# A change to a kernel

A Trainium2 kernel in raw Bass. Each change is traced through the code before it is run; then its result is given, and at the end why.

## The inputs

From the reference program:

~~~python
kernel_name = 'mk_cond_seq_d2_seqx_r2_331cf4'
~~~

The reference program's inputs, by name, type and shape:

~~~text
x: float32 [4, 1024, 512]
cond_1024: float32 [4, 512]
L0_cond_ln_g: float32 [512]
L0_cond_ln_b: float32 [512]
L0_cond_Wg: float32 [512, 512]
L0_cond_bg: float32 [512]
L0_cond_Wb: float32 [512, 512]
L0_cond_bb: float32 [512]
L0_cond_Wqkv: float32 [1536, 512]
L0_cond_bqkv: float32 [1536]
L0_cond_Wp: float32 [512, 512]
L0_cond_bp: float32 [512]
L0_cond_W1: float32 [2048, 512]
L0_cond_b1: float32 [2048]
L0_cond_W2: float32 [512, 2048]
L0_cond_b2: float32 [512]
L1_cond_g1: float32 [512]
L1_cond_w_ada1: float32 [1024, 512]
L1_cond_b_ada1: float32 [1024]
L1_cond_w_qkv: float32 [1536, 512]
L1_cond_b_qkv: float32 [1536]
L1_cond_w_proj: float32 [512, 512]
L1_cond_b_proj: float32 [512]
L1_cond_g2: float32 [512]
L1_cond_w_ada2: float32 [1024, 512]
L1_cond_b_ada2: float32 [1024]
L1_cond_w_fc1: float32 [2048, 512]
L1_cond_b_fc1: float32 [2048]
L1_cond_w_fc2: float32 [512, 2048]
L1_cond_b_fc2: float32 [512]
~~~

## The kernel

This version passes the check below. Parts that the changes do not touch are left out, as marked.

~~~python
from contextlib import ExitStack
from itertools import islice
import concourse.bass as bass
from concourse import mybir
FP32, BF16, F32R = mybir.dt.float32, mybir.dt.bfloat16, mybir.dt.float32r
ALU = mybir.AluOpType
ACT = mybir.ActivationFunctionType
AX = mybir.AxisListType
P = 128
B, T, D = 4, 1024, 512
H, HD = 16, 32
FF = 2048
TT = T // P
KC = D // P
FC = FF // P
HALF = 512
NJ = 4
# ... lines 18 to 24 stand in the diff
           ("fc1", KC, FF), ("fc2", FC, D)]
W_AT = {name: i for i, (name, _, _) in enumerate(TERNARY)}
PIECES = [(i, a, max(1, 2048 // n), n) for i, (_, k, n) in enumerate(TERNARY) for a in range(0, k, max(1, 2048 // n))]
class Chain:
    def __init__(self, eng, sem, start=0, total=None):
        self.eng, self.sem, self.start, self.total, self.n = eng, sem, start, total, 0
    def mark(self, ins):
        self.n += 1
        return ins.then_inc(self.sem, 1)
    def wait(self):
        self.eng.wait_ge(self.sem, self.start + self.n)
    def wait_alone(self):
        self.wait()
        self.eng.sem_inc(self.sem, 1)
        self.n += 1
    def close(self):
        assert self.n == self.total, f"{self.n} instructions are marked, {self.total} stated"
class Semaphores:
    def __init__(self, nc):
        self.nc, self.all = nc, []
    def new(self, name):
        self.all.append(self.nc.alloc_semaphore(name))
        return self.all[-1]
    def clear(self):
        self.nc.clear_and_free_semaphores(self.all)
        self.nc.all_engine_barrier()
def identity(pool, tile, sem):
    pool.memset(tile, 0.0).then_inc(sem, 1)
    pool.wait_ge(sem, 1)
    pool.affine_select(out=tile, in_=tile, compare_op=ALU.not_equal, fill=1.0, base=0,
# ... lines 55 to 57 left out
def prepare(nc, ins, mods, wq, dws):
    ctx, sems = ExitStack(), Semaphores(nc)
    with ctx:
        sb = lambda n, s, d: ctx.enter_context(nc.sbuf_tensor(n, s, d))
        sem = lambda n: sems.new(n)
# ... lines 63 to 78 left out
        part = sb("p_part", [P, len(PIECES)], FP32)
        inv = sb("p_inv", [P, len(TERNARY)], FP32)
        ps = ctx.enter_context(nc.psum_tensor("p_ps", [P, 8, HALF], FP32))
# ... lines 82 to 92 left out
        with nc.Block() as block:
            @block.sync
            def _(sp):
# ... lines 96 to 99 left out
                for dst, src in small:
                    sp.dma_start(dst, src).then_inc(s_small, 16)
# ... lines 102 to 111 left out
            def _(pool):
# ... lines 113 to 120 left out
            def _(pe):
                pe.wait_ge(s_small, 16 * 10)
                pe.wait_ge(s_wgb, 32)
                for i in range(2):
                    for k in range(KC):
                        mm = pe.matmul(ps[0:B, i, :], cT[:, k, :], wgb[:, i, k, :], start=k == 0, stop=k == KC - 1)
                mm.then_inc(s_gb, 1)
                pe.wait_ge(s_id, 2)
                pe.wait_ge(s_cq, 1)
                for k in range(KC):
                    mm = pe.transpose(ps[:, 2, k * B:(k + 1) * B], cq[:, k * P:(k + 1) * P], ident4[:, :])
                mm.then_inc(s_cT, 1)
                pe.wait_ge(s_one, 1)
                for i in range(len(TERNARY)):
# ... lines 135 to 138 left out
                    for g in of[i]:
                        pe.wait_ge(s_sumA if g % 2 else s_sumD, g // 2 + 1)
                        mm = pe.matmul(total(i), ones[:, :], part[:, g:g + 1], start=g == of[i][0], stop=g == of[i][-1])
                    mm.then_inc(s_tot, 1)
                    if 1 <= i <= 2:
                        pe.wait_ge(s_cqT, 1)
                        for j in range(2):
                            for g in of[i - 1]:
                                pe.wait_ge(s_tern, g + 1)
                                _, a, k, n = PIECES[g]
                                for m in range(k):
                                    mm = pe.matmul(ps[0:B, 2 + 2 * i + j, :], cqT[:, a + m, :],
                                                   tern(g)[:, m * n + j * D:m * n + (j + 1) * D],
                                                   start=a + m == 0, stop=a + m == KC - 1)
                        mm.then_inc(s_emb, 1)
            @block.scalar
            def _(act):
                for i in range(len(TERNARY) + 1):
                    for g in of[i] if i < len(TERNARY) else []:
                        if g % 2:
# ... lines 159 to 161 left out
                            act.activation(junk[:, 0:PIECES[g][2] * PIECES[g][3]], flat(g), ACT.Abs,
                                           accum_out=part[:, g:g + 1]).then_inc(s_sumA, 1)
# ... lines 164 to 168 left out
            def _(dve):
# ... lines 170 to 182 left out
                dve.tensor_scalar(cq[:, :], cq[:, :], MAGIC, None, ALU.subtract).then_inc(s_cq, 1)
# ... lines 184 to 194 left out
                def sums(i):
                    for g in of[i]:
                        dve.wait_ge(s_win[g], 16)
                        if g % 2 == 0:
                            dve.tensor_reduce(part[:, g:g + 1], flat(g), AX.X, ALU.add, apply_absolute_value=True).then_inc(s_sumD, 1)
# ... lines 200 to 204 left out
                def ternary(i):
                    for g in of[i]:
# ... lines 207 to 211 left out
                        ch.mark(dve.tensor_scalar(tern(g), flat(g), MAGIC, 1.0, ALU.subtract, ALU.min))
# ... lines 213 to 223 left out
                    if i < len(TERNARY):
                        sums(i)
                    if 2 <= i <= 3:
                        emb(i - 2)
                    if i:
                        ternary(i - 1)
# ... lines 230 to 242 stand in the diff
        sb = lambda n, s, d: ctx.enter_context(nc.sbuf_tensor(name + n, s, d))
        sem = lambda n: sems.new(name + n)
        self.scale, self.out_scale, self.ident = scale, out_scale, ident
        self.qh, self.ql, self.kh, self.kl = stage
        self.staged, self.values, self.tok = staged, values, tok
        self.st = ps[:, 0:4, :]
        self.mx = [ps[:, 4, :], ps[:, 5, :]]
        self.ot = [ps[:, 6, :], ps[:, 7, :]]
        self.mt_ps = ps[0:2 * TT, 7, 256:256 + P]
# ... lines 252 to 269 stand in the diff
        self.s_mx = sem("mx")
        self.s_mxr = sem("mxr")
        self.s_neg, self.s_mhi, self.s_mlo = sem("neg_ok"), sem("mhi"), sem("mlo")
        self.s_mt = sem("mt")
# ... lines 274 to 288 stand in the diff
        def fill(ap, value):
            ch.mark(pool.memset(ap, value))
            ch.wait()
# ... lines 292 to 312 stand in the diff
        act.sem_inc(self.s_exp, self.EXP_CREDIT)
        act.sem_inc(self.s_ots, 1)
# ... lines 315 to 321 stand in the diff
            ok = (lambda kk: 0 <= 4 * i + kk < H) if known else (lambda kk: True)
            head(i, k, H * b + n, ok, 5 if known and n == H else STEPS)
        call(0, 0, True)
        with eng.Fori(0, NQ - 1) as i:
            for k in range(1, NJ + 1):
# ... lines 327 to 352 stand in the diff
                sp.wait_ge(part, 4 * NQ * b + 4 * (row + 1))
        sp.wait_ge(self.s_st, STEPS * (N - NJ + 1) + self.ST_CREDIT)
        r = slice(HD * j, HD * j + HD)
        for dst, at, src in ((self.q, 0, self.qh), (self.q, 1, self.qh), (self.q, 2, self.ql),
                             (self.k, 0, self.kh), (self.k, 1, self.kl), (self.k, 2, self.kh)):
            sp.dma_start(dst[j][HD * at:HD * at + HD, :].bitcast(FP32),
# ... lines 359 to 363 left out
    def first_loads(self, sp, b):
        for j in range(3):
            self.load(sp, b, H * b + j, 0, j)
    def run_sp(self, sp, b, late):
        self.load_m(sp, H * b, 0)
        def head(i, k, N, ok, steps):
            if ok(k + 3):
                self.load(sp, b, N + 3, i + (k + 3) // NJ, (k + 3) % NJ)
            elif ok(k + 2):
                for j in range(NJ):
                    sp.wait_ge(self.s_load[j], self.LD * NQ * (b + 1))
                late()
# ... lines 376 to 412 stand in the diff
            pe.wait_ge(self.s_load[j], self.LD * (round_ + 1))
        pe.wait_ge(self.s_mxr, CHUNKS * N + c + 1)
        t, half = c // 2, c % 2
        pe.matmul(self.mx[c % 2], self.q[j][0:96, t * P:(t + 1) * P],
                  self.k[j][0:96, half * HALF:(half + 1) * HALF], start=True, stop=True).then_inc(self.s_mx, 1)
    def m_transpose(self, pe, N):
        pe.wait_ge(self.s_mlo, N + 1)
        pe.transpose(self.mt_ps, self.mh[:, :].bitcast(FP32), self.ident).then_inc(self.s_mt, 1)
    def scores(self, pe, N, j, s, round_):
        pe.wait_ge(self.s_exp, STEPS * N + s + 1)
        if s == 0:
            pe.wait_ge(self.s_m[j], 16 * (round_ + 1))
        u, i = divmod(s, 4)
        for r in range(2):
            kt = 2 * i + r
# ... lines 428 to 454 stand in the diff
            mm = pe.matmul(self.ot[u][:, t * (HD + 1):(t + 1) * (HD + 1)], self.ots[:, u, t * P:(t + 1) * P],
                           self.fold[:, :], start=True, stop=True)
        mm.then_inc(self.s_otr, 1)
    def prelude_pe(self, pe, b, g):
        for c in (2 * g, 2 * g + 1):
            self.max_chunk(pe, H * b + c // CHUNKS, c // CHUNKS, c % CHUNKS, NQ * b)
    def run_pe(self, pe, b):
        def head(i, k, N, ok, steps):
            for s in range(steps):
                if ok(k):
                    self.scores(pe, N, k % NJ, s, NQ * b + i + k // NJ)
                a = 1 if s < 2 else 2
# ... lines 467 to 474 stand in the diff
                if s == 4 and ok(k - 1):
# ... lines 476 to 531 stand in the diff
        dve.reduce_max(self.mxs[:, c:c + 1], self.mx[c % 2], axis=AX.X).then_inc(self.s_mxr, 1)
    def m_parts(self, dve, N):
        dve.wait_ge(self.s_mxr, CHUNKS * (N + 1) + 2)
        dve.tensor_reduce(self.neg[:, :], self.mxs[:, :].rearrange("p (t h) -> p t h", h=2), AX.X, ALU.max,
                          negate=True).then_inc(self.s_neg, 1)
        dve.wait_ge(self.s_neg, N + 1)
# ... lines 538 to 540 left out
        dve.tensor_tensor(self.mh[:, TT:2 * TT], self.neg[:, :], self.mh[:, 0:TT], ALU.subtract).then_inc(self.s_mlo, 1)
    def divide(self, dve, U, u, n):
        dve.wait_ge(self.s_otr, U + 1 + 2)
        o = self.ot[u][:, 0:4 * (HD + 1)].rearrange("p (t d) -> p t d", t=4)
        dve.reciprocal(self.rec[:, u, :].rearrange("p (t a) -> p t a", a=1), o[:, :, HD:HD + 1]).then_inc(self.s_rec, 1)
        dve.wait_ge(self.s_rec, U + 1)
        dve.scalar_tensor_tensor(self.tok[:, 4 * u:4 * u + 4, bass.ds(n * HD, HD)], o[:, :, 0:HD], self.out_scale,
                                 self.rec[:, u, :].rearrange("p (t a) -> p t a", a=1).broadcast_to([P, 4, HD]),
                                 ALU.mult, ALU.mult).then_inc(self.s_o, 1)
    def prelude_dve(self, dve, b, g):
        for c in (2 * g, 2 * g + 1):
            self.reduce_chunk(dve, H * b + c // CHUNKS, c % CHUNKS)
        if 2 * g + 2 == CHUNKS:
            self.m_parts(dve, H * b)
    def run_dve(self, dve, b, spare):
        def head(i, k, N, ok, steps):
            for s in range(steps):
                a = 1 if s < 2 else 2
                if ok(k + a):
                    for c in range(2):
# ... lines 561 to 571 stand in the diff
def layer0(nc, ins, mod, x_in, x_out, ss1, ident, ps):
    ctx, sems = ExitStack(), Semaphores(nc)
    with ctx:
        sb = lambda n, s, d: ctx.enter_context(nc.sbuf_tensor("a_" + n, s, d))
        sem = lambda n: sems.new("a_" + n)
        w = sb("w", [P, KC, 3 * D], FP32)
# ... lines 578 to 604 left out
        s_qk, s_hi, s_lo = sem("qk"), sem("hi"), sem("lo")
        s_vp, s_val = sem("vp"), sem("val")
# ... lines 607 to 609 left out
        UN = 2 * KC
        att = Attention(nc, ctx, sems, "a_", 1.0, float(D) ** -0.5, ident, stage, (s_hi, s_lo), xv, tok, ps)
# ... lines 612 to 617 left out
        def batches(eng, front, batch):
            front(0)
            with eng.Fori(0, B - 1) as b:
                batch(b, False)
            batch(B - 1, True)
        with nc.Block() as block:
            @block.sync
            def _(sp):
                def front(b):
                    sp.dma_start(xn, x_in[bass.ds(b * T, T), :].rearrange("(t p) d -> p t d", p=P)).then_inc(s_x, 16)
                    for i in range(2):
                        with nc.allow_non_contiguous_dma(reason="512 values a batch"):
                            sp.dma_start(mod_p[:, i, :], mod[bass.ds(b, 1), i, :].rearrange("a (k p) -> p (a k)", p=P)).then_inc(s_mod, 16)
                def first(b):
                    front(0)
                    for dst, src in ((w[:, :, :], ins["wqkvT"].rearrange("(k p) n -> p k n", p=P)),
                                     (bqk[:, :], ins["bqk"]), (bv[:, :], rows(ins["bv"], P))):
                        sp.dma_start(dst, src).then_inc(s_w, 16)
                def batch(b, last):
                    def late():
                        if not last:
                            front(b + 1)
                        sp.dma_start(h1, x_in[bass.ds(b * T, T), :].rearrange("(t p) d -> p t d", p=P)).then_inc(s_res, 16)
                        sp.dma_start(wp, ins["wpT"].rearrange("(k p) n -> p k n", p=P)).then_inc(s_late, 16)
                        sp.dma_start(mod_r.rearrange("p i d -> p (i d)"),
                                     mod[bass.ds(b, 1), :, :].rearrange("a i d -> a (i d)").broadcast_to([P, 2 * D])).then_inc(s_late, 16)
# ... lines 644 to 646 left out
                    for t in range(TT):
                        sp.wait_ge(s_x1, TT * b + t + 1 + 1)
                        sp.dma_start(x_out[bass.ds(b * T + t * P, P), :], h1[:, t, :]).then_inc(s_store, 16)
                sp.sem_inc(s_store, 16)
# ... lines 651 to 653 left out
            def _(pool):
                att.setup_pool(pool)
                def batch(b, last):
                    pool.wait_ge(s_val, TT * (b + 1))
# ... lines 658 to 664 left out
            def _(pe):
                def front(b, prior):
                    for n, (c, k) in enumerate(HALVES):
# ... lines 668 to 671 left out
                        for i in range(4):
                            mm = pe.transpose(ps[:, n, i * P:(i + 1) * P], xn[:, 4 * c + i, k * P:(k + 1) * P], ident)
                        mm.then_inc(s_tr, 1)
                def first(b):
                    front(0, None)
                    pe.wait_ge(s_w, 16 * 3)
                    pe.wait_ge(att.s_set, att.SET)
                    att.credits_pe(pe)
                def batch(b, last):
                    for v in range(2 * UN + TT):
# ... lines 682 to 685 left out
                        if o >= 2 * UN:
                            pe.wait_ge(s_val, TT * b + o - 2 * UN + 1)
                        elif o >= 0:
                            pe.wait_ge(s_lo, 2 * UN * b + o + 1)
                        for k in range(KC):
# ... lines 691 to 693 left out
                            else:
                                t = v - 2 * UN
                                lhs, rhs = hT_f[:, k, t * P:(t + 1) * P], w[:, k, 2 * D:3 * D]
                            mm = pe.matmul(ps[:, bank(v), :], lhs, rhs, start=k == 0, stop=k == KC - 1)
                        mm.then_inc(s_qk if v < 2 * UN else s_vp, 1)
                        if 0 <= v - PRE < att.PRELUDE:
                            att.prelude_pe(pe, b, v - PRE)
                        if v == MT:
                            att.m_transpose(pe, H * b)
                    pe.wait_ge(s_val, TT * (b + 1))
                    att.run_pe(pe, b)
                    pe.wait_ge(att.s_o, 2 * H * (b + 1) + 2)
                    for n, (c, k) in enumerate(HALVES):
                        for i in range(4):
                            mm = pe.transpose(ps[:, n, i * P:(i + 1) * P], tok[:, 4 * c + i, k * P:(k + 1) * P], ident)
                        mm.then_inc(s_op, 1)
# ... lines 710 to 712 left out
                    for t in range(TT):
                        for k in range(KC):
                            mm = pe.matmul(ps[:, t, :], oT[:, k, t * P:(t + 1) * P], wp[:, k, :],
                                           start=k == 0, stop=k == KC - 1)
                        mm.then_inc(s_y, 1)
                    if not last:
# ... lines 719 to 721 left out
            def _(act):
# ... lines 723 to 725 left out
                def modulate(b):
                    act.wait_ge(s_mod, 32 * (b + 1))
                    for n, (c, k) in enumerate(HALVES):
                        if k % 2 == 0:
                            act.wait_ge(s_tr, UN * b + n + 1)
                            act.activation(hT_f[:, k, c * HALF:(c + 1) * HALF], ps[:, n, :], ACT.Identity,
# ... lines 732 to 737 left out
                def batch(b, last):
                    for v, (m, c) in enumerate(UNITS):
                        act.wait_ge(s_qk, 2 * UN * b + v + 1)
                        if v == 2:
                            act.wait_ge(s_store, 16 * TT * b + 16)
                            act.wait_ge(s_ss, TT * b + 1)
                        hi = stage[0] if m < KC else stage[2]
# ... lines 745 to 751 stand in the diff
                            act.activation(oT[:, k, c * HALF:(c + 1) * HALF], ps[:, n, :], ACT.Copy).then_inc(s_opA, 1)
                    if not last:
                        roots(b + 1)
                    for t in range(TT):
                        act.wait_ge(s_var1, TT * b + t + 1)
                        act.activation(sd[1][:, t:t + 1], mv[1][:, t, 1:2], ACT.Sqrt, bias=LN_EPS).then_inc(s_sd1, 1)
                    if not last:
                        modulate(b + 1)
                    for t in range(TT):
                        act.wait_ge(s_x1, TT * b + t + 1 + 1)
                        act.activation(xv[:, t, :], h1[:, t, :], ACT.Square, accum_out=ss1[:, bass.ds(TT * b + t, 1)]).then_inc(s_ss, 1)
                act.sem_inc(s_ss, 1)
# ... lines 764 to 766 left out
            def _(dve):
# ... lines 768 to 777 left out
                def normalize(ch, b):
# ... lines 779 to 782 left out
                    for t in range(TT):
                        dve.tensor_scalar(xn[:, t, :], xn[:, t, :], mv[0][:, t, 0:1], rs[0][:, t:t + 1],
                                          ALU.subtract, ALU.mult).then_inc(s_z, 1)
                    ch.close()
                def modulate(b):
                    dve.wait_ge(s_mod, 32 * (b + 1))
                    for n, (c, k) in enumerate(HALVES):
                        if k % 2 == 1:
                            dve.wait_ge(s_tr, UN * b + n + 1)
                            dve.tensor_scalar(hT_f[:, k, c * HALF:(c + 1) * HALF], ps[:, n, :],
                                              mod_p[:, 0, k:k + 1], mod_p[:, 1, k:k + 1], ALU.mult, ALU.add).then_inc(s_trD, 1)
                def first(b):
                    att.credits_dve(dve)
                    dve.sem_inc(s_x1, 1)
# ... lines 797 to 804 left out
                def batch(b, last):
                    for v in range(2 * UN + TT):
                        if v < 2 * UN:
                            m, c = UNITS[v]
                            dve.wait_ge(s_hi, 2 * UN * b + v + 1)
                            hi, lo = stage[0:2] if m < KC else stage[2:4]
                            cols = slice(c * HALF, (c + 1) * HALF)
                            dve.scalar_tensor_tensor(lo[:, m % KC, cols], ps[:, bank(v), :], bqk[:, m:m + 1],
                                                     hi[:, m % KC, cols], ALU.add, ALU.subtract).then_inc(s_lo, 1)
                        else:
# ... lines 815 to 817 left out
                            dve.tensor_tensor(xv[:, t, :], ps[:, bank(v), :], bv[:, :], ALU.add).then_inc(s_val, 1)
# ... lines 819 to 834 left out
                    for n, (c, k) in enumerate(HALVES):
                        if k % 2 == 1:
                            dve.wait_ge(s_op, UN * b + n + 1)
                            dve.tensor_copy(oT[:, k, c * HALF:(c + 1) * HALF], ps[:, n, :]).then_inc(s_opD, 1)
# ... lines 839 to 841 left out
                    for t in range(TT + 2):
# ... lines 843 to 859 left out
                        if 1 <= t <= TT:
                            dve.wait_ge(s_var1, TT * b + t)
                            dve.tensor_scalar(xv[:, t - 1, :], h1[:, t - 1, :], mv[1][:, t - 1, 0:1], rs[1][:, t - 1:t],
                                              ALU.subtract, ALU.mult).then_inc(s_zt, 1)
# ... lines 864 to 871 left out
def layer1a(nc, ins, mod, wq, dws, x_in, x_out, ss1, ss2, ident, identb, ps):
    ctx, sems = ExitStack(), Semaphores(nc)
    with ctx:
        sb = lambda n, s, d: ctx.enter_context(nc.sbuf_tensor("b_" + n, s, d))
        sem = lambda n: sems.new("b_" + n)
# ... lines 877 to 907 left out
        s_hi, s_whole, s_lo, s_xb, s_ss = sem("hi"), sem("whole"), sem("lo"), sem("xb"), sem("ss_ok")
        UN = 4 * KC
        KINDS = {"X": (KC, sem("xt"), sem("xtc")),
                 "R": (2, sem("dr"), sem("drc")),
                 "QK": (UN, sem("qk"), sem("qf")),
# ... lines 913 to 915 left out
        s_val, s_x2, s_qf = KINDS["V"][2], KINDS["Y"][2], KINDS["QK"][2]
        att = Attention(nc, ctx, sems, "b_", float(HD) ** -0.5, 1.0, ident, stage, (s_hi, s_lo), xv, tok, ps)
# ... lines 918 to 922 left out
        def parts(v):
            m, c = UNITS[v]
            return [x[:, m % KC, c * HALF:(c + 1) * HALF] for x in (stage[0:2] if m < KC else stage[2:4])]
        def products(nxt, tail):
            kinds = {"X": KC, "R": 2, "QK": UN, "V": TT} if nxt else {}
            kinds |= {"T": KC, "Y": TT} if tail else {}
            left = {kind: iter(range(n)) for kind, n in kinds.items()}
# ... lines 930 to 932 left out
            at = order.index(("QK", 9)) + 1 if nxt else len(order)
            return [(kind, n, BANKS[i % len(BANKS)], order[i - len(BANKS)] if i >= len(BANKS) else None,
                     i - at if 0 <= i - at < att.PRELUDE else None) for i, (kind, n) in enumerate(order)]
        MT = 10
        NEXT_ONLY, BOTH, TAIL_ONLY = products(True, False), products(True, True), products(False, True)
        def rounds(eng, attend, work):
            work(NEXT_ONLY, 0, None)
            with eng.Fori(0, B - 1) as b:
                attend(b, False)
                work(BOTH, b + 1, b)
            attend(B - 1, True)
            work(TAIL_ONLY, None, B - 1)
        def count(kind, n, nxt, tail):
            return KINDS[kind][0] * (tail if kind in "TY" else nxt) + n + 1
        with nc.Block() as block:
            @block.sync
            def _(sp):
                def front(b):
                    sp.dma_start(xn, x_in[bass.ds(b * T, T), :].rearrange("(t p) d -> p t d", p=P)).then_inc(s_x, 16)
                    sp.dma_start(mod_r[:, :, :].rearrange("p i d -> p (i d)"),
                                 mod[bass.ds(b, 1), :, :].rearrange("a i d -> a (i d)").broadcast_to([P, 2 * D])).then_inc(s_mod, 16)
                def attend(b, last):
                    def late():
                        if not last:
# ... lines 957 to 964 stand in the diff
                        att.first_loads(sp, nxt)
                    if tail is not None:
                        for t in range(TT):
                            sp.wait_ge(s_x2, TT * tail + t + 1)
                            sp.dma_start(x_out[bass.ds(tail * T + t * P, P), :], xv[:, t, :]).then_inc(s_store, 16)
                front(0)
                for dst, src in ((w[:, :, :], wq["qkv"]), (wp[:, :, :], wq["proj"]), (bqk[:, :], ins["b_qk"]),
                                 (bv[:, :], rows(ins["b_v"], P))):
                    sp.dma_start(dst, src).then_inc(s_w, 16)
                sp.sem_inc(s_store, 16)
                rounds(sp, attend, work)
                sp.wait_ge(s_store, 16 * TT * B + 16)
            @block.gpsimd
            def _(pool):
                def attend(b, last):
                    pool.wait_ge(s_val, TT * (b + 1))
                    att.run_pool(pool, b)
                def work(order, nxt, tail):
# ... lines 983 to 987 left out
                    if nxt is not None:
                        for v in range(OWN, UN):
                            pool.wait_ge(s_whole, (UN - OWN) * nxt + v - OWN + 1)
                            hi, lo = parts(v)
                            pool.tensor_tensor(lo, qf[:, v % 4, :], hi.bitcast(FP32), ALU.subtract).then_inc(s_lo, 1)
                att.setup_pool(pool)
                pool.memset(ones[:, :], 1.0).then_inc(s_one, 1)
                pool.sem_inc(s_xb, 1)
                pool.wait_ge(s_w, 16 * 4)
                rounds(pool, attend, work)
            @block.tensor
            def _(pe):
                pe.wait_ge(s_w, 16 * 4)
                pe.wait_ge(att.s_set, att.SET)
                pe.wait_ge(s_one, 1)
                att.credits_pe(pe)
                def attend(b, last):
                    pe.wait_ge(s_val, TT * (b + 1))
                    pe.wait_ge(s_qf, UN * (b + 1))
                    att.run_pe(pe, b)
                    pe.wait_ge(att.s_o, 2 * H * (b + 1) + 2)
                def work(order, nxt, tail):
                    for kind, n, bank, before, part in order:
                        if before:
                            pe.wait_ge(KINDS[before[0]][2], count(*before, nxt, tail))
                        out = ps[:, bank, :]
                        if kind in "XT":
                            i, src = (0, xq) if kind == "X" else (1, tokq)
                            for t in range(TT):
                                if n == 0:
                                    pe.wait_ge(s_q[i], TT * (tail if i else nxt) + t + 1)
                                mm = pe.transpose(out.bitcast(BF16)[:, t * P:(t + 1) * P], src[t][:, n * P:(n + 1) * P], identb)
                        elif kind == "R":
                            pe.wait_ge(s_dg, nxt + 1)
                            mm = pe.matmul(out, ones[:, :], diag[:, 4 * n:4 * n + 4, :], start=True, stop=True)
                        else:
                            if n == 0:
                                pe.wait_ge(KINDS["T" if kind == "Y" else "X"][2], KC * ((tail if kind == "Y" else nxt) + 1))
                            for k in range(KC):
# ... lines 1027 to 1033 left out
                                mm = pe.matmul(out, lhs, rhs, start=k == 0, stop=k == KC - 1)
                        mm.then_inc(KINDS[kind][1], 1)
                        if part is not None:
                            att.prelude_pe(pe, nxt, part)
                            if part == MT:
                                att.m_transpose(pe, H * nxt)
                rounds(pe, attend, work)
            @block.scalar
            def _(act):
# ... lines 1043 to 1046 left out
                act.sem_inc(s_ss, 1)
# ... lines 1048 to 1052 left out
                def work(order, nxt, tail):
                    m_at = None if nxt is None else ("Y", TT - 1) if tail is not None else ("QK", UN - 1)
# ... lines 1055 to 1058 left out
                    for kind, n, bank, before, part in order:
                        if kind == "Y":
                            act.wait_ge(s_x2, TT * tail + n + 1)
                            act.activation(tok[:, n, :], xv[:, n, :], ACT.Square, accum_out=ss2[:, bass.ds(TT * tail + n, 1)]).then_inc(s_ss, 1)
                            if (kind, n) == m_at:
                                att.m_row(act, H * nxt, 0)
                        if kind not in ("X", "QK", "T"):
                            continue
                        if kind == "QK":
                            m, c = UNITS[n]
                            act.wait_ge(s_qf, UN * nxt + n + 1)
# ... lines 1070 to 1072 left out
                            if n >= OWN:
                                act.wait_ge(s_hi, UN * nxt + n + 1)
# ... lines 1075 to 1077 left out
                                round_(1, tail, tok)
                        else:
                            act.wait_ge(KINDS[kind][1], count(kind, n, nxt, tail))
                            if kind == "X":
                                dst, src = xqT[:, n, :], ps[:, bank, :].bitcast(BF16)
                            else:
                                dst, src = tokqT[:, n, :, :], ps[:, bank, :].bitcast(BF16).rearrange("p (t c) -> p t c", t=TT)
# ... lines 1085 to 1091 stand in the diff
                SC = TT + 3
                FRONT = 2 * TT + SC
                def absmax(ch, i, src, t):
                    ch.mark(dve.tensor_reduce(am[:, i, 0, t:t + 1], src[:, t, :], AX.X, ALU.max, apply_absolute_value=True))
                def scales(ch, i, i_w):
                    ch.wait()
                    ch.mark(dve.tensor_scalar(am[:, i, 1, :], am[:, i, 0, :], Q_EPS, None, ALU.max))
# ... lines 1099 to 1103 left out
                def eight_bits(i, b, t, src, dst):
# ... lines 1105 to 1107 left out
                    dve.tensor_scalar(dst[t], src[:, t, :], MAGIC, -128.0, ALU.subtract, ALU.max).then_inc(s_q[i], 1)
                def norm(ch, b, t, stage_):
                    if stage_ == 0:
                        ch.mark(dve.scalar_tensor_tensor(xn[:, t, :], xn[:, t, :], rs[:, bass.ds(TT * b + t, 1)], mod_r[:, 0, :],
# ... lines 1112 to 1124 left out
                def attend(b, last):
                    ch = Chain(dve, s_vf, FRONT * (b + 1), FRONT)
                    pairs = TT // 2
                    def spare(i):
                        if last:
                            return
                        if i == 0:
                            loads(b + 1)
                        if i > 0 and (i - 1) // 2 < pairs + 2:
                            ch.wait()
                        for stage_ in range(3):
                            pair = i // 2 - stage_
                            if 0 <= pair < pairs:
                                norm(ch, b + 1, 2 * pair + i % 2, stage_)
                        if i == 2 * (pairs + 2):
                            end_front(ch)
                    att.run_dve(dve, b, spare)
                def work(order, nxt, tail):
                    if tail is not None:
                        ch = Chain(dve, s_vt, SC * tail, SC)
                        dve.wait_ge(att.s_o, 2 * H * (tail + 1) + 2)
# ... lines 1146 to 1156 left out
                    for kind, n, bank, before, part in order:
                        if kind not in "XT":
                            src = ps[:, bank, :]
                            dve.wait_ge(KINDS[kind][1], count(kind, n, nxt, tail))
                            if kind == "R":
                                ins_ = dve.tensor_copy(dqr[:, n * HALF:(n + 1) * HALF], src)
                            elif kind == "QK":
# ... lines 1164 to 1166 left out
                                if n >= 4:
                                    dve.wait_ge(s_lo, UN * nxt + n - 3)
# ... lines 1169 to 1182 left out
                            for v in after if kind == "QK" else []:
                                dve.wait_ge(s_hi, UN * nxt + v + 1)
                                hi, lo = parts(v)
                                dve.scalar_tensor_tensor(lo, qf[:, v, :], bqk[:, UNITS[v][0]:UNITS[v][0] + 1], hi,
                                                         ALU.add, ALU.subtract).then_inc(s_lo, 1)
# ... lines 1188 to 1207 left out
def layer1b(nc, ins, mod, wq, dws, x_in, out, ss2, identb, ps):
    N = B * TT
# ... lines 1210 to 1212 left out
    with ctx:
        sb = lambda n, s, d: ctx.enter_context(nc.sbuf_tensor("c_" + n, s, d))
        sem = lambda n: sems.new("c_" + n)
# ... lines 1216 to 1244 left out
        def steps(eng, stages, before_loop=lambda: None):
# ... lines 1246 to 1257 left out
        with nc.Block() as block:
            @block.sync
            def _(sp):
                for b in range(B):
                    sp.dma_start(x[:, TT * b:TT * (b + 1), :],
                                 x_in[b * T:(b + 1) * T, :].rearrange("(t p) d -> p t d", p=P)).then_inc(s_x[b], 16)
                    if b == 0:
# ... lines 1265 to 1267 left out
                        for dst, n in ((b2, "b_fc2"), (b1, "b_fc1")):
                            sp.dma_start(dst[:, :], rows(ins[n], P)).then_inc(s_b, 16)
# ... lines 1270 to 1279 left out
            def _(pool):
# ... lines 1281 to 1289 left out
            def _(pe):
                pe.wait_ge(s_w1, 16)
                def x_transpose(n, r):
                    pe.wait_ge(s_q[0], n + 1)
                    pe.wait_ge(s_xtc, n + 1)
                    for k in range(KC):
                        mm = pe.transpose(xt_ps[:, k * P:(k + 1) * P], xq[:, r, k * P:(k + 1) * P], identb)
                    mm.then_inc(s_xt, 1)
                def fc1(n, r):
                    pe.wait_ge(s_xtc, n + 1 + 1)
                    for j in range(4):
                        pe.wait_ge(s_h, 4 * n + j + 1)
                        for k in range(KC):
                            mm = pe.matmul(f1[:, j, :], xqT[:, r, k, :], w1[:, k, j * HALF:(j + 1) * HALF],
                                           start=k == 0, stop=k == KC - 1)
                        mm.then_inc(s_f1, 1)
                def h_transpose(n, r):
                    pe.wait_ge(s_q[1], n + 1)
                    for k in range(FC):
                        if k % 8 == 0:
                            pe.wait_ge(s_hc, 2 * n + k // 8 + 1)
                        mm = pe.transpose(ht_ps[k // 8][:, k % 8 * P:(k % 8 + 1) * P], hq[:, r, k * P:(k + 1) * P], identb)
                        if k % 8 == 7:
                            mm.then_inc(s_ht, 1)
                def fc2(n, r):
                    pe.wait_ge(s_o, n + 1)
                    for k in range(FC):
                        if k % 8 == 0:
                            pe.wait_ge(s_hc, 2 * n + k // 8 + 1 + 2)
                        mm = pe.matmul(f2, hT[:, r, k, :], w2[:, k, :], start=k == 0, stop=k == FC - 1)
# ... lines 1320 to 1322 left out
            def _(act):
# ... lines 1324 to 1333 left out
                def gelu(n, r):
                    for c in range(2):
                        act.wait_ge(s_h, 4 * n + 2 * c + 2 + 4)
                        part = h[:, r, c * 2 * HALF:(c + 1) * 2 * HALF]
# ... lines 1338 to 1347 left out
            def _(dve):
# ... lines 1349 to 1412 left out
def build(nc, ins, x_in, x_out):
    ctx = ExitStack()
    with ctx:
# ... lines 1416 to 1419 left out
        ident = ctx.enter_context(nc.sbuf_tensor("ident", [P, P], FP32))
        identb = ctx.enter_context(nc.sbuf_tensor("identb", [P, P], BF16))
# ... lines 1422 to 1425 left out
        with nc.Block() as block:
            @block.gpsimd
            def _(pool):
                identity(pool, ident[:, :], s_id)
            @block.vector
            def _(dve):
# ... lines 1432 to 1435 left out
        ps = ctx.enter_context(nc.psum_tensor("ps", [P, 8, HALF], FP32))
# ... lines 1437 to 1465 left out
~~~

## The check

Each version is built for the chip and then run in the instruction-level simulator with its race detector on. The run must end, and the outputs must be finite and agree with the reference within bounds. A version can fail by a data race, a semaphore race, a deadlock, NaN or inf, wrong values, a read of memory that it has not written, or a refusal by the build. The simulator fills memory that was never written with NaN and refuses most reads of bytes that still belong to an earlier tile. The race detector takes semaphore waits and drains, with what follows from them, as order. Queue order serves between TensorE's matmuls and transposes, except in the row-tile case below; on another engine it does not order a compute instruction's write after an earlier compute instruction's read, whatever the distance. It also counts as data races, when nothing orders them, two engines on one PSUM bank and 32-partition quadrant, reads included; two matmuls from different row tiles of one tiling mode into one bank and quadrant; and two Pool instructions in which different Q7 cores both read or both write the same 16 partitions, the cores being counted from each operand's start partition. A wait on an engine's compute instruction covers its earlier compute instructions. Most reads of SBUF or PSUM bytes last written under another tensor's name are refused, padding included.

## Change 1, to the kernel above

~~~diff
--- before.py
+++ after.py
@@ -18,7 +18,7 @@
 NQ = H // NJ
 STEPS = 8
 CHUNKS = 16
-VR = 97
+VW = 64
 LN_EPS, RMS_EPS, Q_EPS = 1e-5, 1e-6, 1e-5
 MAGIC = 12582912.0
 TERNARY = [("ada1", KC, 2 * D), ("ada2", KC, 2 * D), ("qkv", KC, 3 * D), ("proj", KC, D),
@@ -230,13 +230,10 @@
         sems.clear()
 class Attention:
     LD = 6 * 16
-    LO = ["GG", "GD", "GD", "GD", "GD", "GG", "GD", "GD"]
-    RING = {"G": 4, "D": 3}
     ST_CREDIT = NJ * STEPS
     EXP_CREDIT = 2
-    PV_CREDIT = STEPS
-    LP_CREDIT = 2 * STEPS
-    SET = NJ + 2 * 3 + 1 + 3 + 1
+    PV_CREDIT = 2 * STEPS
+    SET = NJ + 2 * 2 + 1 + 2 * 2
     NP = 4
     PRELUDE = CHUNKS - 2
     def __init__(self, nc, ctx, sems, name, scale, out_scale, ident, stage, staged, values, tok, ps):
@@ -252,18 +249,14 @@
         self.q = [sb(f"q{j}", [98, T], F32R) for j in range(NJ)]
         self.k = [sb(f"k{j}", [98, T], F32R) for j in range(NJ)]
         self.p = sb("p", [P, self.NP, 2 * HALF], FP32)
-        self.vb = [sb(f"vb{i}", [P, TT, VR], BF16) for i in range(2)]
-        self.vr = [sb(f"vr{i}", [P, TT, VR], F32R) for i in range(2)]
-        self.r1 = sb("r1", [P, TT, HD], FP32)
-        assert all(NJ * self.made(e) % n == 0 for e, n in self.RING.items())
-        self.lo = {e: [sb(f"lo{e}{i}", [P, HALF], F32R) for i in range(n)] for e, n in self.RING.items()}
-        self.ots = sb("ots", [VR, 2, HALF], FP32)
+        self.vx = [sb(f"vx{i}", [P, TT, VW], FP32) for i in range(2)]
+        self.ots = sb("ots", [P, 2, HALF], FP32)
         self.mxs = sb("mxs", [P, CHUNKS], FP32)
         self.neg = sb("neg", [P, TT], FP32)
         self.mh = sb("mh", [P, 2 * TT], F32R)
         self.mrow = [sb(f"mrow{j}", [2 * TT, P], F32R) for j in range(NJ)]
         self.rec = sb("rec", [P, 2, 4], FP32)
-        self.fold = sb("fold", [VR, HD + 1], FP32)
+        self.fold = sb("fold", [P, HD + 1], FP32)
         self.s_load = [sem(f"load{j}") for j in range(NJ)]
         self.s_m = [sem(f"m{j}") for j in range(NJ)]
         self.s_st = sem("st")
@@ -274,15 +267,12 @@
         self.s_mrow = sem("mrow_ok")
         self.s_exp = sem("exp")
         self.s_pv = sem("pv")
-        self.s_lp = sem("lp")
-        self.s_lo = {e: sem(f"lo{e}_ok") for e in self.RING}
-        self.s_v1, self.s_vh, self.s_v2 = (sem(n) for n in ("v1", "vh", "v2"))
-        self.s_r1, self.s_vl, self.s_v3 = sem("r1_ok"), sem("vl"), sem("v3")
+        self.s_vx = sem("vx_ok")
+        self.s_alone = sem("alone")
         self.s_ots = sem("ots_ok")
         self.s_otr = sem("otr")
         self.s_rec = sem("rec_ok")
         self.s_o = sem("o")
-        self.s_alone = {e: sem(f"alone{e}") for e in ("act", "pool")}
         self.s_set = sem("set")
     def setup_pool(self, pool):
         ch = Chain(pool, self.s_set)
@@ -292,21 +282,18 @@
         for j in range(NJ):
             fill(self.k[j][96:98, :].bitcast(FP32), 1.0)
         for i in range(2):
-            fill(self.vb[i][:, :, VR - 1:VR], 1.0)
-            fill(self.vr[i][:, :, 2 * HD:VR - 1].bitcast(FP32), 0.0)
-            fill(self.vr[i][:, :, VR - 1:VR].bitcast(FP32), 1.0)
+            fill(self.vx[i][:, :, HD + 1:VW], 0.0)
+            fill(self.vx[i][:, :, HD:HD + 1], 1.0)
         fill(self.fold[:, :], 0.0)
-        for r in range(0, 3 * HD, HD):
+        for r in range(0, P, VW):
             ch.mark(pool.affine_select(out=self.fold[:, 0:HD], in_=self.fold[:, 0:HD], compare_op=ALU.not_equal,
                                        fill=1.0, base=-r, pattern=[[-1, HD]], channel_multiplier=1))
             ch.wait()
-        fill(self.fold[VR - 1:VR, HD:HD + 1], 1.0)
+            fill(self.fold[r + HD:r + HD + 1, HD:HD + 1], 1.0)
         assert ch.n == self.SET
-        pool.sem_inc(self.s_lo["G"], self.made("G"))
     def credits_pe(self, pe):
         pe.sem_inc(self.s_st, self.ST_CREDIT)
         pe.sem_inc(self.s_pv, self.PV_CREDIT)
-        pe.sem_inc(self.s_lp, self.LP_CREDIT)
         pe.sem_inc(self.s_otr, 2)
         pe.sem_inc(self.s_mt, 1)
     def credits_act(self, act):
@@ -315,7 +302,6 @@
     def credits_dve(self, dve):
         dve.sem_inc(self.s_mxr, 2)
         dve.sem_inc(self.s_o, 2)
-        dve.sem_inc(self.s_lo["D"], self.made("D"))
     def loop(self, eng, b, head):
         def call(i, k, known):
             n = 4 * i + k
@@ -327,26 +313,6 @@
                 call(i, k, False)
         for k in range(1, NJ + 1):
             call(NQ - 1, k, True)
-    def made(self, e, s=STEPS, r=0):
-        return "".join(self.LO)[:2 * s + r].count(e)
-    def lo_tile(self, e, k, s, r):
-        per, ring = self.made(e), self.RING[e]
-        g = per * k + self.made(e, s, r)
-        at = [i // 2 for i, x in enumerate("".join(self.LO)) if x == e]
-        last_k, last = divmod(g - ring, per)
-        return self.lo[e][g % ring], STEPS * (k - last_k) + s - at[last]
-    def hi_view(self, s, r):
-        return (self.p[:, s % self.NP, r * HALF:(r + 1) * HALF].bitcast(BF16)
-                .rearrange("p (n two) -> p n two", two=2)[:, :, 1])
-    def make_lo(self, eng, e, k, N, s):
-        for r in range(2):
-            if self.LO[s][r] == e:
-                tile, back = self.lo_tile(e, k, s, r)
-                S = STEPS * N + s
-                eng.wait_ge(self.s_exp, S + 1 + self.EXP_CREDIT)
-                eng.wait_ge(self.s_lp, S + 1 - back + self.LP_CREDIT)
-                eng.tensor_tensor(tile[:, :], self.p[:, s % self.NP, r * HALF:(r + 1) * HALF],
-                                  self.hi_view(s, r), ALU.subtract).then_inc(self.s_lo[e], 1)
     def load(self, sp, b, N, row, j):
         if j == 0:
             for part in self.staged:
@@ -376,37 +342,15 @@
             if ok(k + 1):
                 self.load_m(sp, N + 1, (k + 1) % NJ)
         self.loop(sp, b, head)
-    def value_r1(self, pool, n, N, i):
-        if not isinstance(n, int) or n > 0:
-            pool.wait_ge(self.s_v3, N)
-        pool.wait_ge(self.s_v1, N + 1)
-        pool.sem_inc(self.s_alone["pool"], 1)
-        pool.tensor_tensor(self.r1[:, :, :], self.values[:, :, bass.ds(n * HD, HD)], self.vb[i][:, :, 0:HD],
-                           ALU.subtract).then_inc(self.s_r1, 1)
-    def value_lo(self, pool, n, N, i):
-        pool.wait_ge(self.s_vh, N + 1)
-        pool.sem_inc(self.s_alone["pool"], 1)
-        pool.tensor_tensor(self.vr[i][:, :, HD:2 * HD], self.values[:, :, bass.ds(n * HD, HD)],
-                           self.vr[i][:, :, 0:HD].bitcast(FP32), ALU.subtract).then_inc(self.s_vl, 1)
-    def value_v3(self, pool, N, i):
-        pool.wait_ge(self.s_v2, N + 1)
-        pool.tensor_tensor(self.vb[i][:, :, 2 * HD:3 * HD], self.r1[:, :, :], self.vb[i][:, :, HD:2 * HD],
-                           ALU.subtract).then_inc(self.s_v3, 1)
+    def value(self, pool, n, N, i):
+        pool.wait_ge(self.s_pv, STEPS * (N - 1) + self.PV_CREDIT)
+        pool.sem_inc(self.s_alone, 1)
+        pool.tensor_copy(self.vx[i][:, :, 0:HD], self.values[:, :, bass.ds(n * HD, HD)]).then_inc(self.s_vx, 1)
     def run_pool(self, pool, b):
-        self.value_r1(pool, 0, H * b, 0)
-        self.value_lo(pool, 0, H * b, 0)
-        self.value_v3(pool, H * b, 0)
+        self.value(pool, 0, H * b, 0)
         def head(i, k, N, ok, steps):
-            for s in range(steps):
-                if ok(k):
-                    self.make_lo(pool, "G", k, N, s)
-                if ok(k + 1):
-                    if s == 4:
-                        self.value_r1(pool, 4 * i + k + 1, N + 1, (k + 1) % 2)
-                    if s == 5:
-                        self.value_lo(pool, 4 * i + k + 1, N + 1, (k + 1) % 2)
-                    if s == 6:
-                        self.value_v3(pool, N + 1, (k + 1) % 2)
+            if ok(k + 1):
+                self.value(pool, 4 * i + k + 1, N + 1, (k + 1) % 2)
         self.loop(pool, b, head)
     def max_chunk(self, pe, N, j, c, round_):
         if c == 0:
@@ -428,27 +372,17 @@
             mm = pe.matmul(self.st[:, 2 * (s % 2) + r, :], self.k[j][:, kt * P:(kt + 1) * P],
                            self.q[j][:, u * HALF:(u + 1) * HALF], start=True, stop=True)
         mm.then_inc(self.s_st, 1)
-    def hi_pass(self, pe, k, N, s):
+    def values_pass(self, pe, k, N, s):
         u, i = divmod(s, 4)
         pe.wait_ge(self.s_exp, STEPS * N + s + 1 + self.EXP_CREDIT)
         if i == 0:
             pe.wait_ge(self.s_o, 2 * N + u + 1)
         if s == 0:
-            for value in (self.s_v3, self.s_vl):
-                pe.wait_ge(value, N + 1)
+            pe.wait_ge(self.s_vx, N + 1)
         for r in range(2):
-            kt = 2 * i + r
-            mm = pe.matmul(self.ot[u][0:VR, :], self.vb[k % 2][:, kt, :], self.hi_view(s, r), start=kt == 0, stop=False)
+            mm = pe.matmul(self.ot[u][VW * r:VW * (r + 1), :], self.vx[k % 2][:, 2 * i + r, :],
+                           self.p[:, s % self.NP, r * HALF:(r + 1) * HALF], start=i == 0, stop=i == 3)
         mm.then_inc(self.s_pv, 1)
-    def lo_pass(self, pe, k, N, s):
-        u, i = divmod(s, 4)
-        for r in range(2):
-            e, kt = self.LO[s][r], 2 * i + r
-            tile, _ = self.lo_tile(e, k, s, r)
-            pe.wait_ge(self.s_lo[e], self.made(e) * (N + 1) + self.made(e, s, r) + 1)
-            mm = pe.matmul(self.ot[u][0:VR, :], self.vr[k % 2][:, kt, :], tile[:, :],
-                           start=False, stop=kt == TT - 1)
-        mm.then_inc(self.s_lp, 1)
     def out_transpose(self, pe, U, u):
         pe.wait_ge(self.s_ots, U + 1 + 1)
         for t in range(4):
@@ -467,8 +401,8 @@
                 if ok(k + a):
                     for c in range(2):
                         self.max_chunk(pe, N + a, (k + a) % NJ, (2 * s + c + CHUNKS - 4) % CHUNKS, NQ * b + i + (k + a) // NJ)
-                if s == 0 and ok(k - 1):
-                    self.out_transpose(pe, 2 * N - 2, 0)
+                if s == 7 and ok(k):
+                    self.out_transpose(pe, 2 * N, 0)
                 if s == 3 and ok(k + 1):
                     pe.wait_ge(self.s_ots, 2 * N + 1)
                     self.m_transpose(pe, N + 1)
@@ -476,56 +410,34 @@
                     if ok(k + 1):
                         pe.wait_ge(self.s_mrow, N + 2)
                     self.out_transpose(pe, 2 * N - 1, 1)
-                for lag, pass_ in ((1, self.hi_pass), (3, self.lo_pass)):
-                    before = s < lag
-                    if ok(k - before) and not (before and s >= steps):
-                        pass_(pe, k - before, N - before, (s - lag) % STEPS)
+                before = s < 1
+                if ok(k - before):
+                    self.values_pass(pe, k - before, N - before, (s - 1) % STEPS)
         self.loop(pe, b, head)
     def exp(self, act, k, N, s):
         S = STEPS * N + s
         act.wait_ge(self.s_st, S + 1 + self.ST_CREDIT)
         act.wait_ge(self.s_pv, S + 1 - self.NP + self.PV_CREDIT)
-        old_head, old = divmod(s - self.NP, STEPS)
-        for e in self.RING:
-            act.wait_ge(self.s_lo[e], self.made(e) * (N + old_head + 1) + self.made(e, old + 1))
         act.activation(self.p[:, s % self.NP, :], self.st[:, 2 * (s % 2):2 * (s % 2) + 2, :].rearrange("p a n -> p (a n)"),
                        ACT.Exp, scale=self.scale).then_inc(self.s_exp, 1)
     def m_row(self, act, N, j):
         act.wait_ge(self.s_mt, N + 2)
         act.activation(self.mrow[j][:, :], self.mt_ps, ACT.Copy).then_inc(self.s_mrow, 1)
     def out_copy(self, act, U, u):
-        act.wait_ge(self.s_lp, 4 * U + 4 + self.LP_CREDIT)
+        act.wait_ge(self.s_pv, 4 * U + 4 + self.PV_CREDIT)
         act.wait_ge(self.s_otr, U + 1)
-        act.activation(self.ots[:, u, :], self.ot[u][0:VR, :], ACT.Copy).then_inc(self.s_ots, 1)
-    def value_part(self, act, part, n, N, i):
-        act.wait_ge(self.s_lp, STEPS * (N - 1) + self.LP_CREDIT)
-        act.sem_inc(self.s_alone["act"], 1)
-        dst, sem_ = {"v1": (self.vb, self.s_v1), "hi": (self.vr, self.s_vh)}[part]
-        act.activation(dst[i][:, :, 0:HD], self.values[:, :, bass.ds(n * HD, HD)], ACT.Copy).then_inc(sem_, 1)
-    def value_v2(self, act, N, i):
-        act.wait_ge(self.s_r1, N + 1)
-        act.activation(self.vb[i][:, :, HD:2 * HD], self.r1[:, :, :], ACT.Copy).then_inc(self.s_v2, 1)
-    def run_act(self, act, b, s_val):
-        act.wait_ge(s_val, TT * (b + 1))
-        for part in ("v1", "hi"):
-            self.value_part(act, part, 0, H * b, 0)
-        self.value_v2(act, H * b, 0)
+        act.activation(self.ots[:, u, :], self.ot[u], ACT.Copy).then_inc(self.s_ots, 1)
+    def run_act(self, act, b):
         def head(i, k, N, ok, steps):
             for s in range(steps):
                 if ok(k):
                     self.exp(act, k, N, s)
-                if s == 7 and ok(k):
+                if s == 5 and ok(k):
                     self.out_copy(act, 2 * N, 0)
-                if s == 2 and ok(k - 1):
+                if s == 1 and ok(k - 1):
                     self.out_copy(act, 2 * N - 1, 1)
-                if ok(k + 1):
-                    if s == 3:
-                        self.m_row(act, N + 1, (k + 1) % NJ)
-                        self.value_part(act, "v1", 4 * i + k + 1, N + 1, (k + 1) % 2)
-                    if s == 4:
-                        self.value_part(act, "hi", 4 * i + k + 1, N + 1, (k + 1) % 2)
-                    if s == 6:
-                        self.value_v2(act, N + 1, (k + 1) % 2)
+                if s == 3 and ok(k + 1):
+                    self.m_row(act, N + 1, (k + 1) % NJ)
         self.loop(act, b, head)
     def reduce_chunk(self, dve, N, c):
         dve.wait_ge(self.s_mx, CHUNKS * N + c + 1)
@@ -561,11 +473,10 @@
                         self.reduce_chunk(dve, N + a, (2 * s + c + CHUNKS - 4) % CHUNKS)
                 if s == 1 and ok(k + 1):
                     self.m_parts(dve, N + 1)
-                before = s < 1
-                if ok(k - before):
-                    self.make_lo(dve, "D", k - before, N - before, (s - 1) % STEPS)
-                if s in (0, 4) and ok(k - 1):
-                    self.divide(dve, 2 * N - 2 + s // 4, s // 4, 4 * i + k - 1)
+                if s == 7 and ok(k):
+                    self.divide(dve, 2 * N, 0, 4 * i + k)
+                if s == 4 and ok(k - 1):
+                    self.divide(dve, 2 * N - 1, 1, 4 * i + k - 1)
                 if ok(k) and not ok(k + 2) and (s >= 2 or not ok(k + 1)):
                     spare(s - 2 if ok(k + 1) else s + 6)
         self.loop(dve, b, head)
@@ -745,7 +656,7 @@
                         act.activation(hi[:, m % KC, c * HALF:(c + 1) * HALF], ps[:, bank(v), :], ACT.Identity,
                                        bias=bqk[:, m:m + 1]).then_inc(s_hi, 1)
                     att.m_row(act, H * b, 0)
-                    att.run_act(act, b, s_val)
+                    att.run_act(act, b)
                     for n, (c, k) in enumerate(HALVES):
                         if k % 2 == 0:
                             act.wait_ge(s_op, UN * b + n + 1)
@@ -957,8 +868,7 @@
                             front(b + 1)
                         sp.dma_start(bp, rows(ins["b_proj"], P)).then_inc(s_late, 16)
                     att.run_sp(sp, b, late)
-                    for part in (att.s_vl, att.s_v3):
-                        sp.wait_ge(part, H * (b + 1))
+                    sp.wait_ge(att.s_vx, H * (b + 1))
                     sp.dma_start(xv[:, :, :], x_in[bass.ds(b * T, T), :].rearrange("(t p) d -> p t d", p=P)).then_inc(s_res, 16)
                 def work(order, nxt, tail):
                     if nxt is not None:
@@ -1085,7 +995,11 @@
                             act.activation(dst, src, ACT.Copy).then_inc(KINDS[kind][2], 1)
                         if nxt is not None and (kind, n) == m_at:
                             att.m_row(act, H * nxt, 0)
-                rounds(act, lambda b, last: att.run_act(act, b, s_val), work)
+                def attend(b, last):
+                    act.wait_ge(s_lo, UN * (b + 1))
+                    act.wait_ge(s_val, TT * (b + 1))
+                    att.run_act(act, b)
+                rounds(act, attend, work)
                 act.wait_ge(s_ss, TT * B + 1)
             @block.vector
             def _(dve):
~~~

### Trace

1. Hunks in order.
- Constants: `VR = 97` becomes `VW = 64`.
- Class constants: `LO`, `RING`, `LP_CREDIT` go; `PV_CREDIT` is 16; `SET` is restated.
- Buffers: `vb`, `vr`, `r1`, `lo` go; `vx` (two fp32 tiles [128, 8, 64]) comes; `ots` and `fold` grow to 128 rows.
- Semaphores: the `lp`, `lo`, `v1`..`v3`, `vh`, `vl`, `r1` set goes; `s_vx` and one `s_alone` come.
- `setup_pool`: fills `vx`, builds a two-block `fold`.
- Credits for `s_lp` and `s_lo` go.
- `make_lo` and its helpers go.
- Pool: one `value` copy a head.
- PE: `values_pass` replaces the hi and lo passes; `out_transpose` for u=0 moves to s==7.
- ACT: `exp` loses the lo waits; `out_copy` moves to s==5 and s==1; the value parts go.
- DVE: `divide` for u=0 moves to s==7.
- layer0 ACT and layer1a SP and ACT get new waits.

2. Setup count. `fill(self.k[j]...)` gives 4, two fills for each of two `vx` give 4, `fold` 1, and r = 0, 64 give an `affine_select` and a `fill` each, so 4. Total 13; `SET` = 4+4+1+4 = 13. The assert holds. The single-row fills start at partitions 32 and 96, and each is preceded and followed by `ch.wait()`, so the differing Q7 cores are ordered.

3. Arithmetic of `fold`. `vx` columns 0..31 are values, column 32 ones, 33..63 zeros. `values_pass` puts r=0 on `ot[u][0:64]` and r=1 on `ot[u][64:128]`. `fold` has identity at rows 0..31 and 64..95, with ones at [32,32] and [96,32]. So `out_transpose` sums the even and odd key tiles and both denominators. All 128 rows of `ots` are defined, because every row of both halves is written over 512 columns.

4. Operand legality. Stationary `vx[...]` is fp32 [128, 64], moving `p` slice fp32 [128, 512], output one bank. The output starts at 0 or 64, and the Trainium skill's TensorE page takes the column tile from the output's start partition and allows 64. Both use all 128 rows, so no different row tiles meet. It does not give a separate fp32 rule for this.

5. Do the two start flags clear each other? `start=i == 0` for r=0 covers quadrants 0 and 1, for r=1 quadrants 2 and 3. The PSUM page states that a first matmul clears its bank over the quadrants it writes only. The groups are independent, and each ends at i == 3.

6. Can anything break an open group in bank 7? `mt_ps` is bank 7, rows 0..15. The u=1 group runs at PE s = 5, 6, 7 and the next head's 0. `m_transpose` is at s==3, after `wait_ge(s_ots, 2N+1)`, which is the copy of U=2N-1 (one credit, so U+2). `out_transpose(2N-1, 1)` is at s==4 after `s_mrow >= N+2`. Neither falls inside the group.
In a batch's first head `ok(k-1)` is false, so the `s_mrow` wait is skipped. Step 4 of the pass then waits for exp 4, which ACT issues after `m_row` at s==3; that completion covers `m_row`.

7. Bank 6, head N. Steps 0..3 are passed at PE s=1..4. ACT at s==5 waits `s_pv >= 8N+4+16`, exactly those passes. PE at s==7 waits `s_ots >= 2N+2`, the U=2N copy. DVE waits `s_otr >= 2N+3`, the transpose. The next head's step 0 waits `s_o >= 2N+3`, and the divide of U=2N brings `s_o` to 2+2N+1. Each access is ordered.

8. Bank 7 similarly: `out_copy(2N-1, 1)` waits `4(2N-1)+4+16 = 8N+16`, the last pass of head N-1, made at PE s=0. The divide at s==4 makes `s_o` 2N+2, which `2*N + 1 + 1` at step 4 asks for.

9. Order of U on every queue. PE: U=2N-1 at s=4, then 2N at s=7. ACT: s=1, then s=5. DVE: s=4, then s=7. All ascend. `rec[:, u]` is overwritten two U later, after `s_otr`, which follows a PE wait on the older `s_o`. `ots[:, u]` is guarded by `s_otr >= U+1`, the transpose of U-2.

10. `p` slots. `exp` S waits `s_pv >= S-3+16`, the pass of S-4, now the sole reader of that slot. The pass waits `s_exp >= S+1+2`, its own exp. First trip S=0 asks 13 against 16 credits.

11. `vx` reuse. `value` N waits `8(N-1)+16`: N=0 asks 8, N=1 asks 16, N=2 asks 24, meaning head 0 is finished. Indices `(k+1) % 2` and `k % 2` agree, as NJ and H are even. The pass waits `s_vx >= N+1` at step 0. First trip: n=0, then n=1 at k=0; the loop gives 2..13; the final calls give 14 and 15; `ok` stops 16.

12. Is there a cycle? PE s=7 needs exp 5 for scores, reductions from DVE before its divide, and the copy ACT issues after exp 5. That copy needs PE s=4. DVE s=7 does its reductions before `divide`, while PE does `max_chunk` before `out_transpose`. Pool's `value` for head N+1 needs PE s=0 of head N, and PE needs it only at s=1 of head N+1. Nothing circles.

13. Drain call, n=16 with 5 steps. s=0 makes step 7 of head 15, s=1 copies U=2N-1, s=4 transposes and divides it. u=0 of head 15 finished in its own head. No work is dropped by the removed `s >= steps` test, since s=0 is the only carried step.

14. Removed waits. Layer0's ACT no longer waits on `s_val`, yet it no longer reads `xv`; its exp follows PE, which waits on `s_val`. Pool still waits there. Later writers of `xv` follow PE's final `s_o`, hence `s_vx`. In layer1a SP waits `s_vx >= H*(b+1)` before loading `xv`, covering the only attention reader. The new ACT wait `s_lo >= UN*(b+1)` asks for the full count of both producers, so partial mixtures cannot meet it.

15. Leftover names. No printed line still uses `VR`, `s_lp`, `s_vl`, `s_v3`, `r1` or the two-key `s_alone`; omitted lines cannot be checked. SBUF shrinks: roughly 24 KiB a partition leaves and 4 KiB arrives.

16. Weighing. No fault was found. The riskiest new access is `ot[u][64:128]` written beside an open group in the same bank and copied whole by ACT; it is closed by the per-quadrant clearing and `act.wait_ge(self.s_pv, 4 * U + 4 + self.PV_CREDIT)`. The remaining doubt is the fp32 column tile in the builder and the omitted lines. The forecast is a pass.

Verdict before the run: it passes the check (chance of passing: 87 in 100).

### Result

The version passed the check. It also gave the right result on a Trainium2 chip.

## Why change 1 passed

A near version failed with a data race:

~~~text
RaceCondition: Single-core race (core 0)
WRITE(b_p) without proper synchronization with prior op READ(b_p) which is Pool instruction #162, but this WRITE is only synchronized with Pool instructions through #161.
Prior Instruction I-8435 :  PL TensorTensor wait:S[b_whole]>=9 out=[dt.float32r@b_ql_set+3072:[[4096, 128], [1, 512]]] in=[dt.float32@b_p_set:[[4096, 128], [1, 512]], dt.float32@b_qh_set+3072:[[4096, 128], [1, 512]]] op=AluOpType.subtract  update:S[b_lo]++1
[cut]
~~~

From that version to this one:

~~~diff
--- before.py
+++ after.py
@@ -996,5 +996,9 @@
                         if nxt is not None and (kind, n) == m_at:
                             att.m_row(act, H * nxt, 0)
-                rounds(act, lambda b, last: att.run_act(act, b), work)
+                def attend(b, last):
+                    act.wait_ge(s_lo, UN * (b + 1))
+                    act.wait_ge(s_val, TT * (b + 1))
+                    att.run_act(act, b)
+                rounds(act, attend, work)
                 act.wait_ge(s_ss, TT * B + 1)
             @block.vector
~~~

The riskiest point is the first `exp` of a layer1a batch, which writes `self.p`. The near version's message shows Pool's `lo` subtraction reading `b_p` as an input: `qf` uses `p`'s memory there.

The old kernel ordered the two indirectly. `run_act` called `value_v2` before its loop; that waited on `s_r1`, incremented by `value_r1`, which Pool issues after its `lo` subtractions. The change removes that chain. What remains does not cover Pool instruction #162. `s_pv` passes on credits at the start (13 asked, 16 given), and PE's `s_qf` and `s_val` waits count the `QK` and `V` stages, and the `QK` stage's own `dve.wait_ge(s_lo, UN * nxt + n - 3)` asks for at most 12 of the batch's 16. SP's first loads ask only `4 * NQ * b + 4 * (row + 1)`, which is 4 of `s_lo` in batch 0.

The near version had no ACT wait there, and the detector found a write of `b_p` ordered only through Pool instruction #161, while #162 still read it. The writing instruction is cut from the message, but the repair adds waits only on ACT, just before `run_act`, where `exp` is the one writer of `self.p`. `act.wait_ge(s_lo, UN * (b + 1))` asks for all 16 increments of the batch, so every Pool and DVE `lo` subtraction is finished before ACT enters. The deciding rule is the check's: a write after another engine's read needs a wait that covers that read.

The trace in hindsight. The forecast was right. Step 1 is false in saying that layer0's ACT gets a new wait: its hunk only drops `s_val` from the `run_act` call, as step 14 itself says. Step 14 came nearest: it found that the new `s_lo` wait asks for the full count of both producers, but tied it to no memory and never said it protects `p`. Step 10 is false in "now the sole reader of that slot": in layer1a, Pool instruction #162 also reads `b_p`, and `s_pv` (13 asked of 16 credited) does not order it. The risk named in step 16 was closed by real lines, but it was not the fragile place. The `p`/`qf` sharing is declared in left-out lines; the near version's message reveals it. The result settles step 16's doubt about the fp32 column tile: it built, and the result was right on the chip.

To carry over. When a change removes producer stages and their waits, check what else those waits ordered. Here a wait in the value chain also kept `exp` from overwriting memory that Pool still read as `qf`.
